# A change to a kernel

A Trainium2 kernel in Tile. Each change is traced through the code before it is run; then its result is given, and at the end why.

## The inputs

From the reference program:

~~~python
kernel_name = 'mk_conv_preact_d4_conv_nchw1024_54e504'
~~~

The reference program's inputs, by name, type and shape:

~~~text
x: float32 [1, 1024, 64, 64]
L0_conv_log_A: float32 [64]
L0_conv_dt_w: float32 [1, 64]
L0_conv_dt_b: float32 [1]
L0_conv_ln_w: float32 [64, 64]
L0_conv_ln_b: float32 [64, 64]
L1_conv_weight: float32 [1024, 1024]
L1_conv_bias: float32 [1024, 1]
L2_conv_in_proj_w: float32 [3072, 1024]
L2_conv_in_proj_b: float32 [3072]
L2_conv_dw_w: float32 [1024, 1, 3]
L2_conv_dw_b: float32 [1024]
L2_conv_dbc_w: float32 [34, 1024]
L2_conv_dbc_b: float32 [34]
L2_conv_A_log: float32 [2, 8]
L2_conv_Dparam: float32 [2]
L2_conv_mobius: float32 [2, 4]
L2_conv_out_proj_w: float32 [1024, 1024]
L2_conv_out_proj_b: float32 [1024]
L3_conv_weight: float32 [1024, 1024]
L3_conv_bias: float32 [1024, 1]
~~~

## The kernel

This version passes the check below. Parts that the changes do not touch are left out, as marked.

~~~python
from contextlib import ExitStack
import numpy as np
import concourse.bass as bass
import concourse.tile as tile
from concourse import mybir
from concourse._compat import with_exitstack
F32 = mybir.dt.float32
BF16 = mybir.dt.bfloat16
I32 = mybir.dt.int32
AF = mybir.ActivationFunctionType
ALU = mybir.AluOpType
AX = mybir.AxisListType
PSUM = bass.MemoryType.PSUM
DRAM = bass.MemoryType.DRAM
P = 128
C = 1024
HW = 64
N = HW * HW
CT = C // P
NB = 8
FB = N // NB
TPB = FB // P
NT = N // P
R = FB // HW
HEADS, S, DH = 2, 8, 512
NF = 1 + 2 * S
OI = 3 * C // P
FAR = 1e30
LC = P // HEADS
LT = LC - S
NK = -(-N // LT)
NF2 = 3 * HEADS * S
HS = HEADS * S
BW = 64 + NF2
MW = 66
NSPEC = HEADS * S + 1
W1, WX, WR, WG, WO, W3 = range(6)
NW = 3
KH = CT // 2
OG = 2
NG = KH // OG
NP = NB // 2
QB = FB // 2
QO = OG * P
SIDES = {"P1": (0, "b11"), "P2": (1, "b21"), "P6": (4, "t2"), "P7": (5, "t3"), "P5": (3, "t1"),
         "P4": (2, "t4"), "P3": (6, "b22")}
ORDER_A = ["P1", "P2", "P6", "P7", "P5", "P4", "P3"]
ORDER_B = ["P1", "P3", "P2", "P6", "P7", "P5", "P4"]
ORDER_C = ["P1", "P3", "P2", "P5", "P6", "P7", "P4"]
ORDER_D = ["P1", "P5", "P2", "P6", "P7", "P4", "P3"]
HN = N // 2
T0 = HN // P
TR = HW // 2
TW = HW // T0
CH = 2
NPIECE = T0 // 4
_PAR = [("b1", CT), ("bin", OI), ("dww", 3 * CT), ("dwb", CT), ("bout", CT), ("b3", CT),
        ("logA", 2), ("lnw", NT), ("lnb", NT), ("dtw", T0), ("dtb", 1),
        ("Alog", S), ("D", 1), ("mob", 4 * HEADS), ("dbcb", HEADS * NF)]
_CST = [("ident", P), ("fold", LC), ("same", P), ("upto", LC), ("far", LC), ("eye", LC), ("eye8", S),
        ("spec", NF2), ("from", 1), ("to", NK), ("group", P), ("row", P),
        ("gx", NT), ("gy", NT), ("flip", 7)]
def _columns(spec):
    at, out = 0, {}
    for name, n in spec:
        out[name] = slice(at, at + n)
        at += n
    return out, at
PAR, NPAR = _columns(_PAR)
CST, NCST = _columns(_CST)
@with_exitstack
def tile_net(ctx: ExitStack, tc: tile.TileContext, x, par_d, cst_d, w_d, w2_d, dbcw_d, out):
    nc = tc.nc
    const = ctx.enter_context(tc.tile_pool(name="const", bufs=1))
    psum = ctx.enter_context(tc.tile_pool(name="psum", bufs=2, space=PSUM))
    gemm = [None]
    def ps_tp(name):
        return psum.tile([P, FB], F32, tag="tp", name=name)
    dram = ctx.enter_context(tc.tile_pool(name="dram", bufs=1, space=DRAM))
    def ps_tile(tag, bufs, name):
        pool = psum if tag == "tp" else phase[0]
        return pool.tile([P, FB], F32, tag=tag, bufs=bufs, name=name)
    x0_d, x1_d, x2_d = (dram.tile([C, N], F32, name=f"x{i}_d") for i in range(3))
    s_d = [[[dram.tile([P, KH * OG * P], F32, name=f"s{m}_{g}_{i}_d") for i in range(4)]
            for g in range(NG)] for m in range(NW)]
    s2_d = {m: dram.tile([7, 7, P, 2 * QO], F32, name=f"s2_{m}_d") for m in (WG, WO, W3)}
    res_d = dram.tile([C, N], F32, name="res_d")
    tok_d = dram.tile([HEADS * N + NSPEC, DH + NF2], F32, name="tok_d")
    y_d = dram.tile([HEADS * N + P * NK, DH], F32, name="y_d")
    perm_d = dram.tile([HEADS * N, 1], I32, name="perm_d")
    cst = const.tile([P, NCST], F32, name="cst")
    nc.sync.dma_start(cst, cst_d)
    par = const.tile([P, NPAR], F32, name="par")
    nc.sync.dma_start(par, par_d)
    ident = cst[:, CST["ident"]]
    def pcol(name, i, rows=P):
        at = PAR[name].start + i
        return par[:rows, at : at + 1]
    X = [None] * NB
    places = [2, 3, 0, 1]
    def load(nb, d):
        at = places.pop(0)
        places.append(at)
        X[nb] = image[:, :, at * FB : (at + 1) * FB]
        nc.sync.dma_start(X[nb], d[:, nb * FB : (nb + 1) * FB].rearrange("(ct p) n -> p ct n", p=P))
    def save(nb, d):
        nc.scalar.dma_start(d[:, nb * FB : (nb + 1) * FB].rearrange("(ct p) n -> p ct n", p=P), X[nb])
    small = ctx.enter_context(tc.tile_pool(name="small", bufs=2))
    images = ExitStack()
    xpool = images.enter_context(tc.tile_pool(name="xres", bufs=1))
    image = xpool.tile([P, CT, HN], F32, name="image")
    E_ = mybir.EngineType
    stats = const.tile([P, CT, NB, 6], F32, name="stats")
    def take_stats(nb, ct):
        return nc.vector.bn_stats(stats[:, ct, nb, :], X[nb][:, ct, :])
    eps5 = const.tile([P, 1], F32, name="eps5")
    nc.vector.memset(eps5, 1e-5)
    exp_ln = nc.scalar.preload_act_table_set("natural_log_exp_and_others")
    def finish_of(steps):
        while True:
            try:
                next(steps)
            except StopIteration as stop:
                return stop.value
    def rsqrt(v, n, name, rows=P):
        r = small.tile([P, CT], F32, tag="rs_r", name=f"{name}_r")[:rows, :n]
        t = small.tile([P, CT], F32, tag="rs_t", name=f"{name}_t")[:rows, :n]
        nc.scalar.activation(r, v, AF.Ln)
        nc.scalar.activation(r, r, AF.Exp, scale=-0.5)
        yield
        nc.vector.tensor_tensor(t, r, r, ALU.mult)
        nc.vector.scalar_tensor_tensor(t, t, -0.5, v, ALU.mult, ALU.mult)
        nc.vector.scalar_tensor_tensor(r, t, 1.5, r, ALU.add, ALU.mult)
        return r
    def moments(name, tiles, some=None, mv=None):
        if mv is None:
            mv = small.tile([P, 2, CT], F32, tag="gn_mv", name=f"{name}_mv")
        for i in range(len(tiles)) if some is None else some:
            nc.vector.bn_aggr(mv[:, :, i], stats[:, tiles[i]].rearrange("p a b -> p (a b)"))
        n = len(tiles)
        return mv if some is not None else (mv[:, 0, :n], mv[:, 1, :n])
    def columns(tiles, norm, norms):
        for i, ct in enumerate(tiles):
            norms[ct] = tuple(v[:, i : i + 1] for v in norm)
    def norm_steps(name, mean, var, n=CT, layernorm=False, finer=False):
        def tile_(what):
            return small.tile([P, CT], F32, tag=f"gn_{what}", name=f"{name}_{what}")[:, :n]
# ... lines 148 to 170 left out
    src = const.tile([P, NK], I32, name="src")
    dst_ = const.tile([P, NK], I32, name="dst")
    nc.vector.tensor_copy(src, cst[:, CST["from"]].to_broadcast([P, NK]))
    nc.vector.tensor_copy(dst_, cst[:, CST["to"]])
    diag = const.tile([P, LC], F32, name="diag")
    nc.vector.tensor_scalar(diag, cst[:, CST["eye"]], pcol("D", 0), None, ALU.mult)
    with tc.tile_pool(name="spec", bufs=1) as sp:
        rows = sp.tile([NSPEC, DH + NF2], F32, name="spec")
# ... lines 179 to 181 left out
    sort_pool = tc.tile_pool(name="sort", bufs=1, side="right")
    sorts = sort_pool.__enter__()
    lines = [sorts.tile([HEADS * NT, 2, P], F32, name=f"lines{i}") for i in range(2)]
    turned_ = [sorts.tile([P, 2, HEADS * NT], F32, name=f"turned{i}") for i in range(2)]
    swap = [sorts.tile([P, 2, P // 2], F32, name=f"swap{i}") for i in range(2)]
    order_i = sorts.tile([HEADS * NT, P], I32, name="order_i")
    nc.gpsimd.iota(order_i, pattern=[[1, P]], base=0, channel_multiplier=P)
    def make_scores():
        gx, gy = cst[:, CST["gx"]], cst[:, CST["gy"]]
        m4 = par[:, PAR["mob"]].rearrange("p (h i) -> p h i", h=HEADS)
        det = small.tile([P, 2, HEADS], F32, tag="mb_det", name="mb_det")
        for i in range(2):
            nc.vector.tensor_tensor(det[:, i], m4[:, :, i], m4[:, :, 3 - i], ALU.mult)
        dd = small.tile([P, HEADS], F32, tag="mb_d", name="mb_d")
# ... lines 196 to 199 left out
        ms = small.tile([P, HEADS, 4], F32, tag="mb_ms", name="mb_ms")
        nc.vector.tensor_tensor(ms, m4, rs.unsqueeze(2).to_broadcast([P, HEADS, 4]), ALU.mult)
        def t(name):
            return small.tile([P, HEADS, NT], F32, tag=f"mb_{name}", name=f"mb_{name}", bufs=1)
        def tt(out, a, b, op):
            nc.vector.tensor_tensor(out, a, b, op)
        def m(i):
            return ms[:, :, i : i + 1].to_broadcast([P, HEADS, NT])
# ... lines 208 to 263 left out
            def two(x):
                v = x.rearrange("p (u s l) -> p u s l", s=2, l=2 ** bit)
                return v[:, :, 0], v[:, :, 1]
# ... lines 267 to 273 left out
            def like(x):
                return x.rearrange("p (u l) -> p u l", l=2 ** bit)
# ... lines 276 to 286 left out
        def negate(v):
            eng.tensor_scalar(v, v, -1.0, None, ALU.mult)
        def turn_over(t, new):
            rows, _, w = t.shape
            yield "turn"
            pt = ps_tp("sort")
            for c in range(2):
                nc.tensor.transpose(pt[:w, c * rows : (c + 1) * rows], t[:, c], ident[:rows, :rows])
            yield "take"
            nc.scalar.copy(new.rearrange("p c w -> p (c w)"), pt[:w, : 2 * rows])
# ... lines 297 to 334 left out
    def sort_on(quiet, n):
        while coming[0] is not None:
            was = coming[0]
            if was == "compare":
                if n == 0 or not quiet:
                    return
                n -= 1
            coming[0] = next(order, None)
            if was != "compare" or coming[0] != "compare":
                return
    def pause(n, first=None):
        yield first
        for _ in range(n - 1):
            yield
    def sum_weights(m, pool, dma, parts=2, lag=(0, 0)):
        half = KH * OG * P // parts
        for g, at in ((g, slice(i * half, (i + 1) * half)) for g in range(NG) for i in range(parts)):
            def t(name, src=None):
                w = pool.tile([P, half], F32, tag=f"s_{name}", name=f"s{m}_{g}_{name}_{at.start}", bufs=1)
                if src is not None:
                    dma.dma_start(w, src)
                return w
# ... lines 357 to 367 left out
    def sum_weights2(m, pool, dma, width=P, lag=(0, 0)):
        eng = nc.gpsimd
        def sub(out, a, b):
            eng.tensor_tensor(out, a, b, ALU.subtract)
        for c in range(2 * QO // width):
            at = slice(c * width, (c + 1) * width)
            w = pool.tile([P, 7, 4, width], F32, tag="s2", name=f"s2_{m}_{c}", bufs=1)
# ... lines 375 to 397 left out
    mean0 = const.tile([P, CT], F32, name="mean0")
    sum0 = const.tile([P, CT, 2 * NPIECE], F32, name="sum0")
    sq0 = const.tile([P, CT, 2 * NPIECE], F32, name="sq0")
    with tc.issue_after(exp_ln.ins), tc.tile_pool(name="l0x", bufs=2) as lx, \
            tc.tile_pool(name="l0x2", bufs=1) as lx2, \
            tc.tile_pool(name="wsum0", bufs=1, side="right") as wsum0, \
            tc.tile_pool(name="l0", bufs=2) as l0, tc.tile_pool(name="ps0", bufs=2, space=PSUM) as ps0, \
            tc.manual_schedule(engines={E_.DVE, E_.Activation, E_.Pool, E_.PE, E_.SP}):
        NU, NI = CT // CH * 2, CT // CH * 2 * NPIECE
        low = {}
        def half(u):
            c, h = divmod(u, 2)
            return image[:, c * CH : (c + 1) * CH, :] if h else low[c]
        def bring(u):
            c, h = divmod(u, 2)
            if h == 0:
                low[c] = (lx if c in (1, 2) else lx2).tile([P, CH, HN], F32, tag="low", name=f"low{c}")
            nc.sync.dma_start(half(u), x[c * CH * P : (c + 1) * CH * P, h * HN : (h + 1) * HN].rearrange(
                "(ct p) n -> p ct n", p=P))
        def keep(c):
            return nc.sync.dma_start(x0_d[c * CH * P : (c + 1) * CH * P, :HN].rearrange(
                "(ct p) n -> p ct n", p=P), low[c])
        for u in (0, 1, 2, 3, 4, 5, 7):
            bring(u)
        negA0 = const.tile([P, 2], F32, name="negA0")
        nc.scalar.activation(negA0, par[:, PAR["logA"]], AF.Exp)
        nc.vector.tensor_scalar_mul(negA0, negA0, -1.0)
        negA = const.tile([P, S], F32, name="negA")
        nc.scalar.activation(negA, par[:, PAR["Alog"]], AF.Exp)
        nc.vector.tensor_scalar_mul(negA, negA, -1.0)
        dtm = l0.tile([P, T0, P], F32, name="dtm", bufs=1)
        for t in range(T0):
            nc.gpsimd.tensor_scalar(dtm[:, t, :], cst[:, CST["row"]], pcol("dtw", t), None, ALU.mult)
        carry = l0.tile([P, 2, T0], F32, name="carry", bufs=1)
        nc.vector.memset(sum0, 0.0)
        nc.vector.memset(sq0, 0.0)
        nmean0 = l0.tile([P, CT], F32, name="nmean0", bufs=1)
        def unit_stats(u, some):
            c, h = divmod(u, 2)
            for j in some:
                k, i = divmod(j, 4)
                nc.vector.bn_stats(stats[:, c * CH + k, 4 * h + i, :], half(u)[:, k, i * FB : (i + 1) * FB])
        norms = {}
        def norm_chunk(c):
            at = slice(c * CH, (c + 1) * CH)
            mean, var = moments(f"gn0_{c}", range(c * CH, c * CH + CH))
            nc.vector.tensor_copy(mean0[:, at], mean)
            nc.vector.tensor_scalar_mul(nmean0[:, at], mean, -1.0)
            norms[c] = yield from norm_steps(f"gn0_{c}", mean, var, CH, layernorm=True)
        xn, XT, PD, A, dt, PB = {}, {}, {}, {}, {}, {}
        def normalize(n):
            u, j = divmod(n, 4)
            q, k = divmod(j, CH)
            scale, bias = norms[u // 2]
            xn[n] = l0.tile([P, 2, TR, HW // 4], F32, tag=f"xn{k}", name=f"xn{n}")
            part = half(u)[:, k, :].rearrange("p (r a g w) -> p a g r w", r=TR, a=2, g=2)[:, q]
            nc.scalar.activation(xn[n], part, AF.Identity, bias=bias[:, k : k + 1], scale=scale[:, k : k + 1])
        def tile_in(u, t, k):
            v = xn[4 * u + CH * (t // 8) + k].rearrange("p g r w -> p (g r w)")
            return v.rearrange("p (g b j) -> p g j b", g=2, j=4)[:, t // 4 % 2, t % 4]
        def turn_in(i, share, tag="tp"):
            u, g = divmod(i, NPIECE)
            XT[i] = l0.tile([P, 4, CH * P], F32, tag="xt", name=f"xt{i}", bufs=10)
            for b in range(2):
                pt = (psum if tag == "tp" else ps0).tile([P, FB], F32, tag=tag, name=f"xpt{i}_{b}")
# ... lines 463 to 474 left out
        def row_dt(i):
            u, g = divmod(i, NPIECE)
            if g == 0:
                PD[u] = ps0.tile([P, FB], F32, tag="pd", name=f"pd{u}")
            for j in range(4):
                t = 4 * g + j
                nc.tensor.matmul(PD[u][:, : CH * P], dtm[:, t, :], XT[i][:, j, :], start=(t == 0), stop=(t == T0 - 1))
        def decay(u, step):
            if step == 0:
                e = l0.tile([P, CH * P], F32, tag="e", name=f"e{u}", bufs=1)
                m = l0.tile([P, CH * P], F32, tag="m", name=f"m{u}", bufs=1)
# ... lines 486 to 494 left out
            else:
                A[u] = ps0.tile([P, FB], F32, tag="a", name=f"a{u}")
                nc.scalar.activation(A[u][:, : CH * P], dt[u][1], AF.Exp, scale=negA0[:, u % 2 : u % 2 + 1])
        def scan(i):
            u, g = divmod(i, NPIECE)
            c, h = divmod(u, 2)
            for j in range(4):
                xt = XT[i][:, j, :]
                t = 4 * g + j
                nc.vector.tensor_tensor_scan(xt, A[u][:, : CH * P], xt, carry[:, h, t : t + 1] if c else 0.0,
                                             ALU.mult, ALU.add)
        def hand_on(i):
            u, g = divmod(i, NPIECE)
            if u + 2 < NU:
                (nc.gpsimd if u > 1 else nc.vector).tensor_copy(
                    carry[:, u % 2, 4 * g : 4 * g + 4], XT[i][:, :, CH * P - 1])
        def turn_back(i):
            PB[i] = []
            for k in range(CH):
                pb = ps0.tile([P, FB], F32, tag="pb", name=f"pb{i}_{k}")
                for j in range(4):
                    nc.tensor.transpose(pb[:, j * P : (j + 1) * P], XT[i][:, j, k * P : (k + 1) * P], ident)
                PB[i].append(pb)
        def add_up(i):
            u, g = divmod(i, NPIECE)
            c, h = divmod(u, 2)
            for k in range(CH):
                part = half(u)[:, k, :].rearrange("p (r g q j) -> p g r q j", r=TR, g=4, q=4)[:, g]
                at = h * NPIECE + g
                ps = PB[i][k].rearrange("p (j r q) -> p r q j", j=4, r=TR)
                nc.vector.scalar_tensor_tensor(part, ps, 1.0, part, ALU.mult, ALU.add,
                                               accum_out=sum0[:, c * CH + k, at : at + 1])
        def squares(u, j, g=None):
            c, h = divmod(u, 2)
            k, q = divmod(j, 2)
            ct = c * CH + k
            junk = l0.tile([P, HN // 2], BF16, tag="junk", name=f"junk{u}_{j}_{g}", bufs=1)
            if g is None:
                part, at = half(u)[:, k, q * HN // 2 : (q + 1) * HN // 2], h * NPIECE + q
            else:
                part = half(u)[:, k, :].rearrange("p (r w) -> p r w", r=TR)[:, :, 16 * g : 16 * g + 16]
                at = h * NPIECE + g
                junk = junk[:, :FB].rearrange("p (r w) -> p r w", r=TR)
            nc.scalar.activation(junk, part, AF.Square, bias=nmean0[:, ct : ct + 1], accum_out=sq0[:, ct, at : at + 1])
        sums = (None for m in (W1, WX) for _ in sum_weights(m, wsum0, nc.gpsimd, lag=(1, 0)))
        LEAD = 7
        scores = make_scores()
        def score(n):
            for _ in range(n):
                next(scores, None)
# ... lines 545 to 548 left out
        for _ in range(3):
# ... lines 550 to 557 left out
        for _ in scores:
# ... lines 559 to 625 left out
        for _ in sums:
# ... lines 627 to 630 left out
        mean1 = const.tile([P, CT], F32, name="mean1")
        var1 = const.tile([P, CT], F32, name="var1")
        off = l0.tile([P, CT], F32, name="off", bufs=1)
# ... lines 634 to 639 left out
    for nb in range(NB // 2, NB):
        X[nb] = image[:, :, (nb - NB // 2) * FB : (nb - NB // 2 + 1) * FB]
    one_step = ExitStack()
    wpool = one_step.enter_context(tc.tile_pool(name="wts", bufs=5, reuse_waits="tile"))
    gemm.append(one_step.enter_context(tc.tile_pool(name="gemm", bufs=2, space=PSUM)))
    bpool = one_step.enter_context(tc.tile_pool(name="bsets", bufs=KH, reuse_waits="tile"))
    turn_ = [0]
    def b_tile(name, k, pair):
        return bpool.tile([P, FB], F32, tag=name, name=f"{name}_{pair}_{k}")
    def b_sets(B, make, first=False, eng=None):
        def plain(name, row, col, upto=KH):
            B.setdefault(name, [])
            for k in range(len(B[name]), upto):
                t = b_tile(name, k, B["name"])
                make(t, row * KH + k, col)
                B[name].append(t)
        def comb(name, one, two, ks, eng):
            if name not in B:
                B[name] = [b_tile(name, k, B["name"]) for k in range(KH)]
            for k in ks:
                eng.tensor_tensor(B[name][k], B[one][k], B[two][k], ALU.subtract)
# ... lines 661 to 679 left out
    def weights(m, g, i):
        w = wpool.tile([P, KH, OG * P], F32, tag="w", name=f"w{m}_{g}_{i}")
        d = w_d[m, g, (0, 1, 3)[i]] if i < 3 else s_d[m][g][i - 3]
        with tc.issue_after(last_keep.ins):
            nc.sync.dma_start(w, d.rearrange("p (k o) -> p k o", k=KH))
        return w
    def multiply(m, B, put, add, fine=False, begun=False):
        for g in range(NG):
            one, two = ("A", "B") if turn_[0] == 0 else ("B", "A")
            turn_[0] ^= 1
            def banks(tag, what):
                return [gemm[-1].tile([P, FB], F32, tag=tag, name=f"mm{what}_{m}_{B['name']}_{g}_{i}")
                        for i in range(OG)]
            def some(to, w, name, fresh, o, ks=range(KH)):
                for k in ks:
                    nc.tensor.matmul(to[o], w[:, k, o * P : (o + 1) * P], B[name][k],
                                     start=(fresh and k == 0), stop=(k == KH - 1), skip_group_check=True)
            def product(to, i, name, fresh):
                w = weights(m, g, i)
                for o in range(OG):
                    some(to, w, name, fresh, o)
                    if fine and o == 0:
                        yield True
            def out(fn, row, col, ps):
                for o in range(OG):
                    fn(row * KH + g * OG + o, col, ps[o])
            b = banks(two, 2)
            if begun and g == 0:
                a = banks(one, 1)
                wb, wa = weights(m, g, 1), weights(m, g, 0)
                for to, w, name, o, then in ((b, wb, "b21", 0, None), (b, wb, "b21", 1, True),
                                             (a, wa, "b11", 0, True), (a, wa, "b11", 1, "rest")):
                    some(to, w, name, True, o, range(2))
                    if then:
                        yield then
                for to, w, name, fn in ((b, wb, "b21", put), (a, wa, "b11", add)):
                    for o in range(OG):
                        some(to, w, name, True, o, range(2, KH))
                    out(fn, 0, 0, to)
                    yield
            else:
                yield from product(b, 1, "b21", True)
                out(put, 0, 0, b)
                yield
                a = banks(one, 1)
                yield from product(a, 0, "b11", True)
                out(add, 0, 0, a)
                yield
            b = banks(two, 3)
            yield from product(b, 6, "b22", True)
            out(put, 0, 1, b)
            yield
            yield from product(a, 4, "t2", False)
            out(put, 1, 0, a)
            yield
            b = banks(two, 7)
            yield from product(b, 5, "t3", True)
            out(put, 1, 1, b)
            yield
            yield from product(a, 3, "t1", False)
            out(add, 0, 1, a)
            out(add, 1, 1, a)
            yield
            yield from product(b, 2, "t4", False)
            out(add, 1, 0, b)
            yield
    last_B = [None]
    def run(pairs, mats, make, put, add, before=None, after=None, last_eng=None, fine=False, tell=False, B=None, begun=None):
        def sets(i):
            B = begun if begun and i == 0 else {"name": f"{mats[0]}_{pairs[i]}"}
            def steps():
                if before is not None:
                    before(pairs[i])
                yield from b_sets(B, lambda t, ct, col: make(t, ct, 2 * pairs[i] + col), first=(i == 0),
                                  eng=last_eng if i == len(pairs) - 1 else None)
            return B, steps()
        if B is None:
            B, steps = sets(0)
            for _ in range(5 if begun is None else 0):
                next(steps)
        else:
            steps = iter(())
        for i, pair in enumerate(pairs):
            late = steps
            nxt, steps = sets(i + 1) if i + 1 < len(pairs) else (None, iter(()))
            left = 7 * NG * len(mats)
            for m in mats:
                for half in multiply(m, B, lambda o, c, ps: put(m, o, 2 * pair + c, ps),
                                     lambda o, c, ps: add(m, o, 2 * pair + c, ps), fine, begun and i == 0):
                    if half:
                        yield True
                        if half == "rest":
                            for _ in range(5):
                                next(late)
                        continue
                    if tell:
                        yield False
                    left -= 1
                    next(steps if left < 5 else late, None)
                    yield
            if after is not None:
                after(pair)
            last_B[0], B = B, nxt
    def normed(norm):
        def make(t, ct, nb):
            scale, bias = norm[ct]
            nc.scalar.activation(t, X[nb][:, ct, :], AF.Identity, bias=bias, scale=scale)
        return make
    def pointwise(name, m, bias_name, order, src, dst):
        norm = {}
        columns(range(CT), finish_of(norm_steps(f"gn{name}", mean1, var1)), norm)
        def before(pair):
            for nb in (2 * pair, 2 * pair + 1):
                if X[nb] is None:
                    load(nb, src)
        def put(m, o, nb, ps):
            part = X[nb][:, o, :]
            nc.vector.scalar_tensor_tensor(part, ps, pcol(bias_name, o), part, ALU.add, ALU.add)
        def add(m, o, nb, ps):
            part = X[nb][:, o, :]
            nc.vector.tensor_tensor(part, ps, part, ALU.add)
            take_stats(nb, o)
        def after(pair):
            for nb in (2 * pair, 2 * pair + 1):
                save(nb, dst)
        yield from run(order, [m], normed(norm), put, add, before, after)
    sum_pool = tc.tile_pool(name="sums", bufs=1, side="right")
    sum1 = sum_pool.__enter__()
    def forget(pairs):
        for pair in pairs:
            X[2 * pair] = X[2 * pair + 1] = None
    EARLY, LATE = [0, 1], [2, 3]
    forget(EARLY)
    order = sort_work()
    coming[0] = next(order)
    norm2, last = {}, NP * NG * 7 - 1
    FIRST, SECOND = ([row * KH + g * OG + o for row in range(2) for o in range(OG)] for g in range(NG))
    sums = (busy for f in (sum_weights(WR, sum1, nc.scalar, lag=(1, 1)),
                               sum_weights2(WG, sum1, nc.scalar, lag=(1, 1))) for busy in f)
    with tc.manual_schedule(engines={E_.DVE, E_.PE, E_.Pool, E_.Activation}):
        for i, _ in enumerate(pointwise("l1", W1, "b1", [3, 2] + EARLY, x0_d, x1_d)):
            busy = next(sums, None) if i % 14 < 13 else None
            sort_on(not busy, (0, 0, 0, 0, 3, 2, 1, 2, 1, 3, 3, 3, 0, 0)[i % 14])
            if i == last - 6:
                chain = norm_steps("gn2a", *moments("gn2a", FIRST), len(FIRST), finer=True)
            elif last - 6 < i < last - 1:
                next(chain)
            elif i == last - 1:
                columns(FIRST, finish_of(chain), norm2)
                mv2 = moments("gn2b", SECOND, range(2))
                name = f"{WX}_{EARLY[0]}"
                begun = {"name": name, **{b: [b_tile(b, k, name) for k in range(2)] for b in ("b21", "b11")}}
                for b, row in (("b21", 1), ("b11", 0)):
                    for k in range(2):
                        normed(norm2)(begun[b][k], row * KH + k, 2 * EARLY[0])
        for _ in sums:
            pass
    sum_pool.__exit__(None, None, None)
    def before2(pair):
        for nb in (2 * pair, 2 * pair + 1):
            if X[nb] is None:
                load(nb, x1_d)
    rg_pool = tc.tile_pool(name="l2r", bufs=4)
    rg_pools = [rg_pool.__enter__()]
    part, silus = {}, []
    def put2b(m, o, nb, ps):
        part[o, nb] = rg_pools[-1].tile([P, FB], F32, tag="rg", name=f"rg{o}_{nb}")
        nc.scalar.copy(part[o, nb], ps)
    def add2b(m, o, nb, ps):
        r = part.pop((o, nb))
        nc.vector.tensor_tensor(r, ps, r, ALU.add)
        silus.append((o, nb, r))
    def activate(n, dma=nc.sync):
        for o, nb, r in silus[:n]:
            nc.scalar.activation(r, r, AF.Silu, bias=pcol("bin", CT + o))
        for o, nb, r in silus[:n]:
            dma.dma_start(res_d[o * P : (o + 1) * P, nb * FB : (nb + 1) * FB], r)
        del silus[:n]
    with tc.tile_pool(name="l2a", bufs=2) as pa, tc.tile_pool(name="l2a2", bufs=1) as pa2, \
            tc.tile_pool(name="ps2a", bufs=1, space=PSUM) as psa:
        NV = P + HEADS * NF
        both = pa.tile([P, CT, NV], F32, name="both", bufs=1)
        row = pa2.tile([P, 2 * TPB + 1, HEADS, NF2], F32, name="row", bufs=1)
        carry = pa.tile([P, CT, 2], F32, name="carry", bufs=1)
        end = pa.tile([P, CT], F32, name="end", bufs=1)
        xs, done, accs = {}, {}, {}
        dbcb = par[:, PAR["dbcb"]]
        def tok_rows(t0, q, n, c0, h):
            return tok_d[h * N + t0 : h * N + t0 + q * P, c0 : c0 + n].rearrange("(q p) c -> p q c", p=P)
        def conv(o, nb):
            side = nb % 2
            xo = xs[o]
            n = f"{o}_{nb}"
            cv = psa.tile([P, FB], F32, tag="cv", name=f"cvp{n}", bufs=2)
            if side == 1:
                nc.vector.tensor_copy(carry[:, o, :], xo[:, 2 * FB :])
            at = side * FB
            nc.scalar.activation(cv, xo[:, at : at + FB], AF.Identity, bias=pcol("dwb", o),
                                 scale=pcol("dww", 3 * o))
            for t in (1, 2):
                nc.vector.scalar_tensor_tensor(cv, xo[:, at + t : at + t + FB], pcol("dww", 3 * o + t), cv,
                                               ALU.mult, ALU.add)
            if nb == NB - 1:
                e = end[:, o : o + 1]
                nc.vector.tensor_scalar(e, xo[:, 2 * FB : 2 * FB + 1], pcol("dww", 3 * o), pcol("dwb", o),
                                        ALU.mult, ALU.add)
                nc.vector.scalar_tensor_tensor(e, xo[:, 2 * FB + 1 :], pcol("dww", 3 * o + 1), e,
                                               ALU.mult, ALU.add)
            return o, nb, cv
        def turn(o, nb, cv):
            pair, side = divmod(nb, 2)
            h, c0 = o // KH, (o % KH) * P
            t0 = nb * FB - 1
            n = f"{o}_{nb}"
            xt = pa.tile([P, TPB, NV], F32, tag="xt", name=f"l2xt{n}", bufs=3)
            for q0 in (0, 2):
                pt = ps_tp(f"l2pt{n}_{q0}")[:, : 2 * NV]
                for q in range(2):
                    nc.tensor.matmul(pt[:, q * NV : (q + 1) * NV], cv[:, (q0 + q) * P : (q0 + q + 1) * P],
                                     both[:, o, :], start=True, stop=True)
                nc.scalar.copy(xt[:, q0 : q0 + 2, :].rearrange("p q c -> p (q c)"), pt)
            if pair not in accs:
                accs[pair] = pa.tile([P, 2 * TPB + 1, HEADS * NF], F32, tag="acc", name=f"acc{pair}", bufs=2)
            acc = accs[pair][:, side * TPB : (side + 1) * TPB, :]
            old = acc if nb in done else dbcb.unsqueeze(1).to_broadcast([P, TPB, HEADS * NF])
            done[nb] = True
            nc.gpsimd.tensor_tensor(acc, xt[:, :, P:], old, ALU.add)
            xt = xt[:, :, :P]
            if nb == 0:
                nc.sync.dma_start(tok_d[h * N : h * N + P - 1, c0 : c0 + P], xt[1:, 0, :])
                nc.sync.dma_start(tok_rows(t0 + P, TPB - 1, P, c0, h), xt[:, 1:, :])
            else:
                nc.sync.dma_start(tok_rows(t0, TPB, P, c0, h), xt)
        def put2a(m, o, nb, ps):
            pair, side = divmod(nb, 2)
            if side == 0:
                xs[o] = pa.tile([P, 2 + 2 * FB], F32, tag="xs", name=f"xs{o}_{pair}", bufs=4)
                if pair == 0:
                    nc.vector.memset(xs[o][:, :2], 0.0)
                else:
                    nc.vector.tensor_copy(xs[o][:, :2], carry[:, o, :])
            nc.scalar.copy(xs[o][:, 2 + side * FB : 2 + (side + 1) * FB], ps)
        CONVS = 2
        have, ready, due, due2, due3, made = set(), [], [], [], [], []
        def add2a(m, o, nb, ps):
            pair, side = divmod(nb, 2)
            part = xs[o][:, 2 + side * FB : 2 + (side + 1) * FB]
            nc.vector.tensor_tensor(part, ps, part, ALU.add)
            nc.scalar.activation(part, part, AF.Silu, bias=pcol("bin", o))
            have.add((o, nb))
            if side == 0:
                ready.append((o, nb))
                if (o, nb + 1) in have:
                    ready.append((o, nb + 1))
            elif (o, nb - 1) in have:
                ready.append((o, nb))
        def follow():
            for c in due3:
                turn(*c)
            made[:] = [conv(*c) for c in due]
            due3[:] = due2
            due2[:] = []
            due[:] = ready[:CONVS]
            del ready[:CONVS]
        def follow_on():
            for o, nb, ps in made:
                cv = pa.tile([P, FB], F32, tag="cv", name=f"cv{o}_{nb}", bufs=4)
                nc.scalar.activation(cv, ps, AF.Silu)
                due2.append((o, nb, cv))
            made[:] = []
        def finish(pair):
            n = 2 * TPB
            yield
            acc = accs[pair].rearrange("p b (h f) -> p b h f", h=HEADS)
            if pair == NP - 1:
                nc.vector.memset(acc[:, n], 0.0)
                nc.scalar.activation(end, end, AF.Silu)
                pe = ps_tp("end_pt")
                nc.tensor.transpose(pe[:CT, :P], end, ident)
                et = pa.tile([CT, P], F32, name="end_t", bufs=1)
                nc.scalar.copy(et, pe[:CT, :P])
                for h in range(HEADS):
                    nc.sync.dma_start(tok_d[h * N + N - 1 : h * N + N, :DH].rearrange("a (b c) -> (a b) c", c=P),
                                      et[h * KH : (h + 1) * KH, :])
                pz = ps_tp("end_dbc")
                for o in range(CT):
                    nc.tensor.matmul(pz[:1, : HEADS * NF], end[:, o : o + 1], both[:, o, P:], start=(o == 0), stop=(o == CT - 1))
                nc.vector.tensor_tensor(accs[pair][:1, n], pz[:1, : HEADS * NF], dbcb[:1], ALU.add)
                n += 1
            def t(name):
                w = pa.tile([P, 2 * TPB + 1, HEADS], F32, tag=f"sp_{name}", name=f"sp_{name}{pair}", bufs=1)
                return w[:, :n]
            f = acc[:, :n]
            v, m, e, u, d = t("v"), t("m"), t("e"), t("u"), t("d")
            nc.vector.tensor_copy(v, f[:, :, :, 0])
            nc.vector.tensor_scalar(m, v, 0.0, None, ALU.max)
            nc.scalar.activation(e, v, AF.Abs)
            nc.scalar.activation(e, e, AF.Exp, scale=-1.0)
            nc.vector.tensor_scalar(u, e, 1.0, None, ALU.add)
            nc.vector.tensor_scalar(d, u, -1.0, None, ALU.add)
            nc.vector.tensor_tensor(d, e, d, ALU.subtract)
            nc.vector.reciprocal(v, u)
            nc.vector.tensor_tensor(d, d, v, ALU.mult)
            nc.scalar.activation(u, u, AF.Ln)
            nc.vector.tensor_tensor(u, u, d, ALU.add)
            nc.vector.tensor_tensor(u, u, m, ALU.add)
            nc.vector.tensor_copy(row[:, :n, :, HS], u)
            t0 = pair * 2 * FB - 1
            for h in range(HEADS):
                nc.vector.tensor_tensor(row[:, :n, h, h * S : (h + 1) * S], f[:, :, h, 1 : 1 + S],
                                        u[:, :, h].unsqueeze(2).to_broadcast([P, n, S]), ALU.mult)
                c0 = (2 * HEADS + h) * S
                nc.vector.tensor_copy(row[:, :n, h, c0 : c0 + S], f[:, :, h, 1 + S :])
                if pair == 0:
                    nc.sync.dma_start(tok_d[h * N : h * N + P - 1, DH:], row[1:, 0, h, :])
                    nc.sync.dma_start(tok_rows(t0 + P, 2 * TPB - 1, NF2, DH, h), row[:, 1 : 2 * TPB, h, :])
                else:
                    nc.sync.dma_start(tok_rows(t0, 2 * TPB, NF2, DH, h), row[:, : 2 * TPB, h, :])
                if n > 2 * TPB:
                    nc.sync.dma_start(tok_d[h * N + N - 1 : h * N + N, DH:], row[:1, 2 * TPB, h, :])
        forget(LATE)
        with tc.manual_schedule(engines={E_.DVE, E_.PE, E_.Pool, E_.Activation}):
            nc.sync.dma_start(both[:, :, P:], dbcw_d)
            nc.gpsimd.tensor_copy(both[:, :, :P], ident.unsqueeze(1).to_broadcast([P, CT, P]))
            nc.gpsimd.memset(row, 0.0)
            ends, i, chain = iter(()), -1, None
            for half in run(EARLY + LATE, [WX], normed(norm2), put2a, add2a, before2,
                            last_eng=nc.vector, fine=True, tell=True, begun=begun):
                if len(norm2) < CT:
                    n = len(SECOND)
                    if chain is None:
                        moments("gn2b", SECOND, range(2, 4), mv2)
                        chain = norm_steps("gn2b", mv2[:, 0, :n], mv2[:, 1, :n], n, finer=True)
                        turns = 0
                    turns += 1
                    if turns < 3:
                        next(chain), next(chain)
                    else:
                        columns(SECOND, finish_of(chain), norm2)
                if half:
                    if coming[0] == "take":
                        sort_on(True, 0)
                    if due3:
                        turn(*due3.pop(0))
                elif half is False:
                    turned = bool(due3)
                    follow()
                    follow_on()
                if half is not None:
                    continue
                i += 1
                if i > 14 and i % 14 == 4:
                    ends = finish(i // 14 - 1)
                next(ends, None)
                if coming[0] != "turn" or not turned:
                    sort_on(True, (0, 0, 0, 1, 3, 1, 0, 2, 0, 2, 3, 3, 0, 0)[i % 14])
            while coming[0] is not None:
                sort_on(True, 1)
            forget(EARLY)
            units = run([3, 2] + EARLY, [WR], normed(norm2), put2b, add2b, before2, fine=True, B=last_B[0])
            total, first, given = NP * 2 * NG * 7, 11, 0
            def next_units(upto):
                nonlocal given
                if given < upto:
                    given += 1
                    next(units, None)
            while ready or due or due2 or due3:
                follow()
                next_units(8)
                follow_on()
                next_units(8)
                activate(len(silus))
            for _ in finish(NP - 1):
                pass
    sort_pool.__exit__(None, None, None)
    with tc.tile_pool(name="l2r2", bufs=6) as prg, tc.tile_pool(name="l2g", bufs=6) as pgat, tc.tile_pool(name="l2b", bufs=2) as pb, tc.tile_pool(name="l2h", bufs=1) as ph, \
            tc.tile_pool(name="ps2b", bufs=1, space=PSUM) as psb:
        rg_pools.append(prg)
        G2 = [ph.tile([P, P], F32, name=f"G{i}") for i in range(2)]
        B2 = [(ph.tile([MW, P], F32, name=f"bts{i}"), ph.tile([MW, S, LC], F32, name=f"cd{i}"))
              for i in range(2)]
        for g in (*G2, *B2[0], *B2[1]):
            nc.gpsimd.memset(g, 0.0)
        eye8 = cst[: HEADS * S, CST["eye8"]]
        turn = cst[:, CST["ident"].start : CST["fold"].stop]
        rows, decay_, steps_ = {}, {}, {}
        def gather(k):
            rows[k] = g = pgat.tile([P, DH + NF2], F32, tag="g", name=f"g{k}")
            nc.gpsimd.indirect_dma_start(
                out=g[:, :], out_offset=None, in_=tok_d[:, :],
                in_offset=bass.IndirectOffsetOnAxis(ap=src[:, k : k + 1], axis=0),
            )
        def step_sums(k):
            steps_[k] = ds = pb.tile([P, LC], F32, tag="ds", name=f"ds{k}")
            nc.scalar.activation(ds, cst[:, CST["upto"]], AF.Identity, scale=rows[k][:, DH + HS : DH + HS + 1])
        def turn_rows(k):
            pr = ps_tp(f"pr{k}")
            R, BC, D = pr[:, :LC], pr[:BW, LC : LC + P + LC], pr[:, 2 * LC + P : 3 * LC + P]
            nc.tensor.matmul(BC, rows[k][:, DH + NF2 - BW :], turn, start=True, stop=True)
            nc.tensor.matmul(R, cst[:, CST["same"]], steps_.pop(k), start=True, stop=True)
            return R, BC, D
        def spread_decay(k, R, BC, D):
            bts, cd = B2[k % 2]
            nc.vector.tensor_copy(bts[:HS], BC[64 : 64 + HS, :P])
            cj = pb.tile([P, 1], F32, tag="cj", name=f"cj{k}")
            nc.vector.scalar_tensor_tensor(D, R, 1.0, cst[:, CST["eye"]], ALU.mult, ALU.mult,
                                           accum_out=cj)
            nc.vector.scalar_tensor_tensor(D, R, cj, cst[:, CST["far"]], ALU.subtract, ALU.max)
            E = decay_[k] = pb.tile([P, S, LC], F32, tag="E", name=f"E{k}")
            nc.vector.tensor_tensor(E, D.unsqueeze(1).to_broadcast([P, S, LC]),
                                    negA.unsqueeze(2).to_broadcast([P, S, LC]), ALU.mult)
            nc.vector.tensor_tensor(cd[:HS], BC[64 + 2 * HS : 64 + 3 * HS, P:].unsqueeze(1).to_broadcast([HS, S, LC]),
                                    eye8.unsqueeze(2).to_broadcast([HS, S, LC]), ALU.mult)
        def cross(k):
            bts, cd = B2[k % 2]
            pg = psb.tile([P, FB], F32, tag="g", name=f"pg{k}")
            nc.tensor.matmul(pg, bts, cd.rearrange("p s t -> p (s t)"), start=True, stop=True)
            return pg
        def weigh(k, pg):
            E = decay_.pop(k)
            Ef = E.rearrange("p s t -> p (s t)")
            nc.vector.tensor_tensor(Ef, Ef, pg, ALU.mult)
            K = pg[:, :LC]
            nc.vector.tensor_reduce(K, E.rearrange("p s t -> p t s"), AX.X, ALU.add)
            for h in range(HEADS):
                at = slice(h * LC, (h + 1) * LC)
                nc.vector.tensor_tensor(G2[k % 2][at, at], K[at], diag[at], ALU.add)
        def apply(k):
            py = psb.tile([P, FB], F32, tag="y", name=f"py{k}")
            nc.tensor.matmul(py, G2[k % 2], rows.pop(k)[:, :DH], start=True, stop=True)
            if k + 1 < NK:
                for h in range(HEADS):
                    nc.scalar.copy(rows[k + 1][h * LC : h * LC + S, :DH], py[h * LC : h * LC + S])
            y = pb.tile([P, DH], F32, tag="y", name=f"y{k}")
            nc.scalar.copy(y, py)
            return y
        def scatter(k, y):
            nc.gpsimd.indirect_dma_start(
                out=y_d[:, :], out_offset=bass.IndirectOffsetOnAxis(ap=dst_[:, k : k + 1], axis=0),
                in_=y[:, :], in_offset=None,
            )
        sums = (None for m in (WO, W3) for _ in sum_weights2(m, ph, nc.sync, 64, lag=(1, None)))
        pgs = {}
        with tc.manual_schedule(engines={E_.DVE, E_.PE, E_.Pool, E_.Activation}):
            while given < first:
                next_units(total)
            for k in range(5):
                gather(k)
            step_sums(0)
            for k in range(-1, NK + 1):
                upto = first + (k + 2) * (total - first) // (NK + 2)
                turned = turn_rows(k + 1) if k + 1 < NK else None
                if k > 0:
                    weigh(k - 1, pgs.pop(k - 1))
                if turned is not None:
                    spread_decay(k + 1, *turned)
                if k + 2 < NK:
                    step_sums(k + 2)
                next_units(upto)
                y = apply(k - 1) if k > 0 else None
                if 0 <= k < NK:
                    pgs[k] = cross(k)
                if k + 1 < NK:
                    nc.scalar.activation(decay_[k + 1], decay_[k + 1], AF.Exp)
                if y is not None:
                    scatter(k - 1, y)
                if 4 < k + 5 < NK:
                    gather(k + 5)
                next_units(upto)
                if given // 2 % 14 != 12:
                    next(sums, None)
                if len(silus) > 3:
                    activate(4)
            while given < total:
                next_units(total)
            next(units, None)
            while silus:
                activate(4, nc.gpsimd)
            for _ in sums:
                pass
    rg_pool.__exit__(None, None, None)
    one_step.close()
    images.close()
    wq = ctx.enter_context(tc.tile_pool(name="wq", bufs=10, reuse_waits="tile"))
    xq = ctx.enter_context(tc.tile_pool(name="xq", bufs=4, reuse_waits="tile"))
    bq = ctx.enter_context(tc.tile_pool(name="bq", bufs=13, reuse_waits="tile"))
    tq = ctx.enter_context(tc.tile_pool(name="tq", bufs=2, reuse_waits="tile"))
    yq = ctx.enter_context(tc.tile_pool(name="yq", bufs=2, reuse_waits="tile"))
    pq = ctx.enter_context(tc.tile_pool(name="pq", bufs=2, space=PSUM))
    JOB, HALVES = 49, {"C": (0, 0), "Q": (1, 1), "V": (1, 0)}
    def two_steps(jobs, norm2):
        kinds = [kind for kind, _, _ in jobs]
        turning = kinds.index("last")
        orders = [ORDER_B if kind == "out" else ORDER_A for kind in kinds]
        orders[turning - 1 : turning + 1] = ORDER_C, ORDER_D
        norm3 = {}
        at = {}
        held = {}
        inner = {}
        bank = {}
        def then(slot, f):
            at.setdefault(slot, []).append(f)
        def tile_of(j, name):
            if (j, name) not in held:
                held[j, name] = bq.tile([P, KH, FB], F32, tag="b", name=f"q{name}_{jobs[j][1]}_{jobs[j][2]}")
            return held[j, name]
        def piece(t, row, col):
            return t[:, 2 * row : 2 * row + 2, col * QB : (col + 1) * QB]
        def rows_of(d, row, nb, k0=0, n=KH):
            r0 = (row * KH + k0) * P
            return d[r0 : r0 + n * P, nb * FB : (nb + 1) * FB].rearrange("(k p) n -> p k n", p=P)
        def fetch(d, pair, row, col, key):
            held[key] = t = xq.tile([P, KH, FB], F32, tag="x", name="x" + "_".join(map(str, key)))
            (nc.scalar if key[0] else nc.sync).dma_start(t, rows_of(d, row, 2 * pair + col))
        def less(eng, to, a, b):
            eng.tensor_tensor(to, a, b, ALU.subtract)
        def fill(j, name, row, col, k):
            scale, bias = (norm3 if kinds[j] == "last" else norm2)[row * KH + k]
            nc.scalar.activation(tile_of(j, name)[:, k], held[j, "x", name][:, k], AF.Identity,
                                 bias=bias, scale=scale)
        def comb(j, to, a, b, k):
            less(nc.vector, tile_of(j, to)[:, k], tile_of(j, a)[:, k], tile_of(j, b)[:, k])
        def inner_sum(j, name, i):
            if i == 0:
                for r in range(2):
                    for c in range(2):
                        inner[j, name, f"b{r + 1}{c + 1}"] = piece(tile_of(j, name), r, c)
            t = f"t{i + 1}"
            inner[j, name, t] = tq.tile([P, 2, QB], F32, tag=t, name=f"{t}_{name}_{jobs[j][1]}_{jobs[j][2]}")
            a, b = (("b12", "b11"), ("b22", "t1"), ("t2", "b11"), ("b21", "t2"))[i]
            less(nc.gpsimd, inner[j, name, t], inner[j, name, a], inner[j, name, b])
        def gate(j, name, row, col, k, step):
            m, pair = jobs[j][1:]
            c = tile_of(j, name)
            if step == 0:
                nc.scalar.activation(c[:, k], c[:, k], AF.Silu, bias=pcol("bin", (m - WX) * CT + row * KH + k))
                nc.scalar.activation(c[:, k], c[:, k], AF.Silu)
            elif step == 1:
# ... lines 1218 to 1224 left out
        def load_y(j, name, row, col):
            held[j, "y", name] = t = yq.tile([P, TPB, DH], F32, tag="y", name=f"yq{jobs[j][2]}_{name}")
            nb = 2 * jobs[j][2] + col
            nc.scalar.dma_start(t, y_d[row * N + nb * FB : row * N + (nb + 1) * FB, :].rearrange(
                "(q p) c -> p q c", p=P))
        def quarter_stats(t, row, nb, k):
            nc.vector.bn_stats(stats[:, row * KH + k, nb, :], t[:, k])
# ... lines 1232 to 1234 left out
                def begin(row=row, steps=steps):
                    nc.scalar.preload_act_table_set("natural_log_exp_and_others")
                    steps[0] = norm_steps(f"gn3_{row}", *moments(f"gn3_{row}", range(row * KH, row * KH + KH)), KH, finer=True)
                def go_on(steps=steps):
                    next(steps[0])
                def end(row=row, steps=steps):
                    columns(range(row * KH, row * KH + KH), finish_of(steps[0]), norm3)
# ... lines 1242 to 1251 left out
            def on(slot, f, *a):
                then(s0 + slot, lambda: f(*a))
# ... lines 1254 to 1276 left out
            def alias(to, old):
                held[j, to] = tile_of(j, old)
# ... lines 1279 to 1285 left out
            def add_in(eng, to, a, row, col):
                x, y = piece(tile_of(j, to), row, col), piece(tile_of(j, a), row, col)
                eng.tensor_tensor(x, x, y, ALU.add)
# ... lines 1289 to 1310 left out
                def hand_over():
                    for new, old in (("b11", "C"), ("b21", "V"), ("b12", "Z"), ("b22", "Q")):
                        held[j + 1, new] = tile_of(j, old)
# ... lines 1314 to 1333 left out
                    def one(name=name, nb=nb, row=row, k=k, o=o):
                        c = tile_of(j, name)[:, k]
                        if kind == "last":
                            x = held[j, "x", name][:, k]
                            nc.vector.scalar_tensor_tensor(c, c, pcol("b3", o), x, ALU.add, ALU.add)
                            return
                        nc.scalar.activation(c, c, AF.Silu, bias=pcol("bout", o))
                        if quick:
                            nc.vector.tensor_tensor(c, c, held[j, "x", name][:, k], ALU.add)
                            quarter_stats(tile_of(j, name), row, nb, k)
# ... lines 1344 to 1348 left out
                def take_image(name=name, nb=nb, row=row, k=0):
                    nc.gpsimd.dma_start(tile_of(j, name)[:, k : k + 2], rows_of(x1_d, row, nb, k, 2), accum_op=ALU.add)
                def keep(name=name, nb=nb, row=row):
                    nc.scalar.dma_start(rows_of(x2_d, row, nb), tile_of(j, name))
# ... lines 1353 to 1384 left out
        def product(j, outer, name):
            _, m, pair = jobs[j]
            (a, block), (b, operand) = SIDES[outer], SIDES[name]
            w = wq.tile([P, 2, QO], F32, tag="w", name=f"wq{m}_{pair}_{outer}{name}")
# ... lines 1389 to 1396 left out
            if new:
                bank[j, outer, tag] = pq.tile([P, OG, QB], F32, tag=tag, name=f"q{m}_{pair}_{outer}{name}")
# ... lines 1399 to 1412 left out
        for slot in range(min(at), max(max(at), end + 6) + 1):
# ... lines 1414 to 1425 left out
def _side():
    i = np.arange(HW)
    r = np.float64(np.float32(1) / np.float32(HW - 1))
    t = (i * r).astype(np.float32)
    a = (1 - t.astype(np.float64)).astype(np.float32)
    lin = (i * r - a.astype(np.float64)).astype(np.float32)
    lin[-1] = 1
    return lin
def _constants():
# ... lines 1435 to 1445 left out
    c[: HEADS * S, CST["eye8"]] = np.tile(np.eye(S), (HEADS, 1))
# ... lines 1447 to 1456 left out
    c[:, CST["gx"]] = np.tile(lin, HW).reshape(NT, P).T
    c[:, CST["gy"]] = np.repeat(lin, HW).reshape(NT, P).T
    return c
_OUT = (1, C, HW, HW)
def kernel(**inputs):
# ... lines 1462 to 1464 left out
    def cols(a):
        return a.reshape(-1, P).T
    def rows(a):
        return np.broadcast_to(a.reshape(1, -1), (P, a.size))
# ... lines 1469 to 1475 left out
    def pixels(a):
        return a.reshape(2, TR, 4, 4, 4).transpose(1, 3, 0, 2, 4).reshape(P, 2 * T0)
# ... lines 1478 to 1480 left out
    par[:, PAR["dtw"]] = np.tile(g["L0_conv_dt_w"].reshape(4, TW, 4).transpose(1, 0, 2).reshape(TW, T0), (TR, 1))
# ... lines 1482 to 1486 left out
    def halves(w):
        v = w.reshape(2, NG, OG * P, 2, KH, P)
        return v.transpose(1, 0, 3, 5, 4, 2).reshape(NG, 4, P, KH * OG * P)
    def quarters(w):
        v = w.reshape(2, 2, QO, 2, 2, 2, P)
        return v.transpose(0, 3, 1, 4, 6, 5, 2).reshape(16, P, 2 * QO)
# ... lines 1493 to 1503 left out
    args = [nc.dram_tensor(k, v.shape, F32, kind="ExternalInput").ap() for k, v in arrays.items()]
    out = nc.dram_tensor("out_0_dram", (C, N), F32, kind="ExternalOutput").ap()
# ... lines 1506 to 1510 left out
~~~

## The check

Each version is built for the chip and then run in the instruction-level simulator with its race detector on. The run must end, and the outputs must be finite and agree with the reference within bounds. A version can fail by a data race, a semaphore race, a deadlock, NaN or inf, wrong values, a read of memory that it has not written, or a refusal by the build. The simulator fills memory that was never written with NaN and refuses most reads of bytes that still belong to an earlier tile. Tile gives a tile its slot at its first write; tiles of one tag take their slots in the order in which the code first writes them, while other ready work may be reordered; a deadlock over slots is found when the kernel is built.

## Change 1, to the kernel above

~~~diff
--- before.py
+++ after.py
@@ -843,7 +843,9 @@
     rg_pools = [rg_pool.__enter__()]
     part, silus = {}, []
     def put2b(m, o, nb, ps):
-        part[o, nb] = rg_pools[-1].tile([P, FB], F32, tag="rg", name=f"rg{o}_{nb}")
+        at = rg_pools.pop(0)
+        rg_pools.append(at)
+        part[o, nb] = at.tile([P, FB], F32, tag="rg", name=f"rg{o}_{nb}")
         nc.scalar.copy(part[o, nb], ps)
     def add2b(m, o, nb, ps):
         r = part.pop((o, nb))
@@ -1054,7 +1056,7 @@
     sort_pool.__exit__(None, None, None)
     with tc.tile_pool(name="l2r2", bufs=6) as prg, tc.tile_pool(name="l2g", bufs=6) as pgat, tc.tile_pool(name="l2b", bufs=2) as pb, tc.tile_pool(name="l2h", bufs=1) as ph, \
             tc.tile_pool(name="ps2b", bufs=1, space=PSUM) as psb:
-        rg_pools.append(prg)
+        rg_pools[:] = [prg] * 6 + rg_pools * 4
         G2 = [ph.tile([P, P], F32, name=f"G{i}") for i in range(2)]
         B2 = [(ph.tile([MW, P], F32, name=f"bts{i}"), ph.tile([MW, S, LC], F32, name=f"cd{i}"))
               for i in range(2)]
~~~

### Trace

1. Hunk 1: `put2b` takes the front entry of `rg_pools`, moves it to the back and allocates the `rg` tile ([128, 512] fp32, 2 KiB per partition) from it. Hunk 2: on entry to the second block the list becomes six entries of `prg` (`l2r2`, bufs=6) and four of `rg_pool` (`l2r`, bufs=4). No instruction, shape, PSUM bank or pool size changes; only the slot of each tile moves.

2. First phase. The list holds one pool, so pop and append give `l2r` as before. At the switch `rg_pools * 4` is four references to `l2r`. Tile j of the second phase goes to `prg` when j % 10 < 6, otherwise to `l2r`. `rg_pool.__exit__` comes after the second block, so both pools are open for every allocation.

3. Life of an `rg` tile: ScalarE writes it in `nc.scalar.copy(part[o, nb], ps)`, VectorE adds in `add2b`, then `activate` runs Silu on ScalarE and the store to `res_d`. The slot is free only after that store. The Trainium skill (PSUM — Partial Sum Buffer) states that the ScalarE queue is strict FIFO. Both blocks sit in `manual_schedule` with `E_.Activation`. The question: does a copy wait on a slot whose holder's Silu is written later?

4. One group g of `multiply` has seven steps, each handling OG = 2 tiles per call. S1 puts (0,0). S2 adds (0,0). S3 puts (0,1). S4 puts (1,0). S5 puts (1,1). S6 adds (0,1) and (1,1). S7 adds (1,0). That is 8 tiles per group.

5. Yield count. With `fine=True` and `tell=False`, each step yields once halfway and once after `out`, so step s ends at `given` = 2s. The total is 4·2·2·7 = 112, which is 8 groups of 14. The first phase stops at `given` ≤ 8: S1 tiles A0, A1, S3 tiles B0, B1, S4 tiles C0, C1, six tiles on four slots. C takes the slots of A, which `activate(len(silus))` released after `given` 4. If the loop makes four or more trips, `l2r` holds B0, B1, C0, C1 at the switch.

6. Second phase, start. `while given < first` runs to 11. S5 at 10 makes j = 0, 1 in `prg`. At k = -1, upto = 11 + 101 // 76 = 12, with LT = 56 and NK = 74. S6 at 12 queues B0, B1, j0, j1, so `len(silus) > 3` holds and `activate(4)` frees them. S7 at 14 queues C0, C1, and two entries wait.

7. Pacing. upto grows by 1 or 2 per trip and a trip calls `next_units` twice, so `given` moves at most 2 per trip, at most one `out` step, and the `activate` test follows each trip.

8. Group 1 (`given` 16 to 28). At 16, j2, j3 go to `prg` slots 3 and 4. At 18 the add makes `silus` C0, C1, j2, j3, all activated. At 20, j4, j5 fill `prg`. At 22, j6, j7 go to `l2r`, whose four earlier tiles are all activated. At 24, j8, j9 go to `l2r`. At 26, j4, j5, j8, j9 are activated. At 28, j6, j7 wait.

9. Group 2. At 30, j10, j11 go to `prg`, where nothing is live. At 32, j6, j7, j10, j11 are activated. j12 to j15 go to `prg` at 34 and 36, four live of six. At 38, j16, j17 go to `l2r`, empty since 32.

10. General bound. In a group with tiles a (S1), b (S3), c (S4), d (S5), the live set is the previous c plus a at S1, and b, c, d at S5. The previous c and the new a span previous d, six consecutive j; b, c, d are also six consecutive j. Six consecutive j hold at most six `prg` entries and at most four `l2r` entries. Even under strict rotation a slot returns after 10 allocations, and every tile is activated within 6.

11. Last group: the second phase makes 64 − 6 = 58 tiles, j up to 57. Group 7 is j50 to j57: a, b, c in `prg`, six slots; d = j56, j57 in `l2r`. `given` reaches 112 within the loop, and `while silus: activate(4, nc.gpsimd)` stores c. No put follows.

12. Suppose the first loop ended early, so `given` < 8 at the switch. At `given` 6 or 7, `l2r` holds at most A and B. C becomes j0, j1 and D j2, j3 in `prg`. The first `l2r` entry, j6, arrives at 20 (S3 of group 1), after the activations at 12 and onward have cleared A and B. That case closes as well.

13. Values: `part` and `silus` carry the tile objects, so each add, Silu and store uses the tile that the copy wrote in full. Tile names stay unique per pool and both pools already carry tag `rg` at the same size, so space is unchanged. `b_sets` is partly left out and the printed part does not touch these pools.

14. Weighing. The riskiest new access is the copy into j6, j7 in `l2r` at `given` 22, which needs slots held over from the first phase. `if len(silus) > 3: activate(4)` at `given` 12 and 18 places their Silu and store earlier in program order. No slot cycle, stale read or changed value is expected; the version should pass.

Verdict before the run: it passes the check (chance of passing: 90 in 100).

### Result

The version passed the check. It also gave the right result on a Trainium2 chip.

## Why change 1 passed

A near version deadlocked:

~~~text
DeadlockException: Deadlock detected!
Tile rg4_7_6671 (needed by I-6672, InstTensorCopy from kernel.py::849) is waiting for a slot of tag 'rg' of pool 'l2r' (bufs=4); all of that tag's slots are held by rg0_7_6541, rg1_7_6543, rg4_6_6577, rg5_6_6579.
Tile w2_1_4_7033 (needed by I-7034, InstDMACopy from kernel.py::684) is waiting for a slot of tag 'w' of pool 'wts' (bufs=5); all of that tag's slots are held by w2_0_2_6749, w2_0_3_6675, w2_1_0_6881, w2_1_1_6825, w2_1_6_6972.
Tile s2_4_1_6903 (needed by I-6904, InstDMACopy from kernel.py::376) is waiting for a slot of tag 's2' of pool 'l2h' (bufs=1); all of that tag's slots are held by s2_4_0_6724.
[cut]
~~~

From that version to this one:

~~~diff
--- before.py
+++ after.py
@@ -1057,5 +1057,5 @@
     with tc.tile_pool(name="l2r2", bufs=6) as prg, tc.tile_pool(name="l2g", bufs=6) as pgat, tc.tile_pool(name="l2b", bufs=2) as pb, tc.tile_pool(name="l2h", bufs=1) as ph, \
             tc.tile_pool(name="ps2b", bufs=1, space=PSUM) as psb:
-        rg_pools[:] = [rg_pools[0]] * 4 + [prg] * 6
+        rg_pools[:] = [prg] * 6 + rg_pools * 4
         G2 = [ph.tile([P, P], F32, name=f"G{i}") for i in range(2)]
         B2 = [(ph.tile([MW, P], F32, name=f"bts{i}"), ph.tile([MW, S, LC], F32, name=f"cd{i}"))
~~~

The rule comes from the code: an `rg` slot is freed only after `add2b`, the Silu and the store in `activate`. The tightest point is the fifth product of the first group. The four slots of `l2r` can then hold the (0,1) tiles, added one step later, and the (1,0) tiles, added two steps later.

`rg_pools[:] = [prg] * 6 + rg_pools * 4` sends the first six new tiles to the empty `prg`. The first return to `l2r` comes at `given` 22, or 20 if the switch fell at 6, after `if len(silus) > 3: activate(4)` has run at 12 and 18. From then on the live tiles lie within six consecutive allocations: at most six in `prg`, four in `l2r`.

The near version's `[rg_pools[0]] * 4 + [prg] * 6` starts with `l2r`. Its message shows `rg4_7_6671` waiting on slots held by `rg0_7_6541`, `rg1_7_6543`, `rg4_6_6577` and `rg5_6_6579`. Their Silu is written after the blocked `nc.scalar.copy` on the same engine, inside the `tc.manual_schedule` block that lists `E_.Activation`, and the Trainium skill (PSUM — Partial Sum Buffer) states that this queue is strict FIFO. The waits on `wts` and `l2h` likely follow from this one. In the original kernel `rg_pools[-1]` sent that tile to `prg`.

The trace in hindsight. Steps 5 and 6 decided it: with the switch at `given` 8, `l2r` is full and the next put goes to `prg`; step 10 carries the bound to the end. Step 14 named j6, j7 as the riskiest access, while the near run shows the sharper point is the put at `given` 10. Step 8's "slots 3 and 4" was a guess at the allocator and carries no weight. Steps 5 and 12 left `given` at the switch open and skipped values under 6; the near message narrows it to 6 or 8, since at 4 or less `rg4_7` would have drawn `prg`.

To carry over. When tiles of one tag are rotated over two pools in mid-stream, list the tiles still held in the older pool at the switch, and check that the first entries of the rotation point to a pool with free slots until the holders' releasing instructions have been written.
